# A change to a kernel

A Trainium2 kernel in raw Bass. Each change is traced through the code before it is run; then its result is given, and at the end why.

## The inputs

From the reference program:

~~~python
kernel_name = 'mk_gnn_preln_d1_gnn_r8_93fdd7'
_drawn_inputs = setup_inputs
def setup_inputs(seed: int=0):
    np.random.seed(seed)
    _w = jnp.asarray
    def _rec_inputs():
        import jax
        import jax.numpy as jnp
        _gk = jax.random.key(seed)
        x = -0.000202 + 1 * jax.random.normal(jax.random.fold_in(_gk, 1), (6250, 128), jnp.float32)
        _s = jax.random.randint(jax.random.fold_in(_gk, 2), (100000,), 0, 6250, jnp.int32)
        _d = jax.random.randint(jax.random.fold_in(_gk, 3), (100000,), 0, 6250, jnp.int32)
        _loop = jnp.arange(6250, dtype=jnp.int32)
        src = jnp.concatenate([_s, _d, _loop])
        dst = jnp.concatenate([_d, _s, _loop])
        _o = jnp.argsort(dst, stable=True)
        src = src[_o]
        dst = dst[_o]
        edge_type_3 = jax.random.randint(jax.random.fold_in(_gk, 12), (206250,), 0, 3, jnp.int32)
        node_type_3 = jax.random.randint(jax.random.fold_in(_gk, 13), (6250,), 0, 3, jnp.int32)
        return (x, src, dst, edge_type_3, node_type_3)
    x, src, dst, edge_type_3, node_type_3 = _rec_inputs()
    def _L0_gnn_setup():
        import jax, jax.numpy as jnp
        import numpy as np
        N_NODES = 6250
        N_EDGES = 100000
        D = 128
        T = 3
        NODE_IN = D + T * D
        key = jax.random.key(seed)
        ks = jax.random.split(key, 8)
        scale = 0.05
        return {'node_feature': jax.random.normal(ks[0], (N_NODES, D), jnp.float32), 'W_e': jax.random.normal(ks[1], (T, D, D), jnp.float32) * scale, 'b_e': jnp.zeros((T, D), jnp.float32), 'W_n': jax.random.normal(ks[2], (T, D, NODE_IN), jnp.float32) * scale, 'b_n': jnp.zeros((T, D), jnp.float32), 'edge_src': jax.random.randint(ks[3], (N_EDGES,), 0, N_NODES, jnp.int32), 'edge_dst': jax.random.randint(ks[4], (N_EDGES,), 0, N_NODES, jnp.int32), 'edge_type': jax.random.randint(ks[5], (N_EDGES,), 0, T, jnp.int32), 'node_type': jax.random.randint(ks[6], (N_NODES,), 0, T, jnp.int32)}
    _L0_gnn_all = _L0_gnn_setup()
    _L0_gnn_in = {k: v for k, v in _L0_gnn_all.items() if k in ('W_e', 'b_e', 'W_n', 'b_n')}
    del _L0_gnn_all
    return {'x': x, 'src': src, 'dst': dst, 'edge_type_3': edge_type_3, 'node_type_3': node_type_3, 'L0_gnn_W_e': _L0_gnn_in['W_e'], 'L0_gnn_b_e': _L0_gnn_in['b_e'], 'L0_gnn_W_n': _L0_gnn_in['W_n'], 'L0_gnn_b_n': _L0_gnn_in['b_n']}
def setup_inputs(seed=0):
    import zlib
    import numpy as np
    out = dict(_drawn_inputs(seed))
    spreads = {'L0_gnn_b_e': (0.0, 0.1), 'L0_gnn_b_n': (0.0, 0.1)}
    factors = {}
    for name, (base, spread) in spreads.items():
        noise = np.random.default_rng([zlib.crc32(name.encode()), seed]).standard_normal(out[name].shape)
        drawn = base * np.exp(spread * noise) if base else spread * noise
        out[name] = jnp.asarray(drawn.astype(out[name].dtype))
    for name, factor in factors.items():
        out[name] = (out[name] * factor).astype(out[name].dtype)
    return out
~~~

## The kernel

This version passes the check below. Parts that the changes do not touch are left out, as marked.

~~~python
import concourse.bass as bass
from concourse import mybir
from contextlib import ExitStack
F32 = mybir.dt.float32
I32 = mybir.dt.int32
BF16 = mybir.dt.bfloat16
F16 = mybir.dt.float16
ALU = mybir.AluOpType
ACT = mybir.ActivationFunctionType
AX_X = mybir.AxisListType.X
P = 128
T = 3
EPS = 1e-5
TPG = 4
GE = TPG * P
UN = 4
HN = 8
CHUNKS = (8, 24)
# ... lines 19 to 35 stand in the diff
MC = 7
SLOPE = 15.5
SLACK = 64
AHEAD = 72
def build(nc, x, src, dst, etype, ntype, w_e, b_e, w_n, b_n, out):
    N, D = x.shape
    E = src.shape[0]
    NB = -(-N // P)
    NF = N // P
    NR = N - NF * P
    NR16 = NR // 16 * 16
# ... lines 47 to 67 stand in the diff
    own_hT = nc.dram_tensor("own_hT", [NB, D, P], F32, kind="Internal").ap()
    D0, D1 = 1, NS - 8
    DENSE = [("build", k) for k in range(BG)]
# ... lines 71 to 75 left out
    EARLY = BG
    SIZE = {"build": 2, "prod": 3, "finish": 9}
    def dealt(finishing):
# ... lines 79 to 81 left out
        hand, at, room = {}, EARLY, 0.0
        for s in steps:
# ... lines 84 to 86 left out
                room -= SIZE[DENSE[z][0]]
                z += 1
            hand[s], at = DENSE[at:z], z
# ... lines 90 to 100 stand in the diff
            fin.append(max(ready[i] + 1, fin[-1] + 2 if fin else 0))
        return at, last, ready, order, fin
# ... lines 103 to 109 left out
    ADD_S, ADD_D, THROUGH = [], [], []
    n = 0
    for s in range(STEPS):
        if s < NS:
            n += 1
# ... lines 115 to 121 stand in the diff
        return [q for q in range(NQ) if LAST[q] + 1 == s]
    def turns_of(s):
        return [q for q in range(NQ) if LAST[q] + 1 == s]
# ... lines 125 to 141 left out
    with ExitStack() as ctx:
        def sb(name, shape, dt=F32):
            return ctx.enter_context(nc.sbuf_tensor(name, shape, dt))
        def sem(name):
            return ctx.enter_context(nc.semaphore(name))
        acc = sb("acc", [P, T, NA])
        nodes = acc[:, :, LEFT:LEFT + NB * P]
        flat = acc[:, :, :].rearrange("p t n -> p (t n)")
        mem = sb("mem", [P, NB * 3 * D // 2])
# ... lines 151 to 168 stand in the diff
                  for a in range(2)]
# ... lines 170 to 179 stand in the diff
        mid = sb("mid", [P, GB])
        bound = sb("bound", [P, GB])
        all_ok = sb("all_ok", [P, 1])
# ... lines 183 to 192 stand in the diff
        bias_p = spare[0:3, 3 * TD:5 * TD].rearrange("t (k o) -> t k o", k=2)
        bias_h = spare[0:3, 5 * TD:6 * TD].bitcast(BF16).rearrange("t (k o) -> t k o", k=2)
# ... lines 195 to 219 left out
        made = work[:, MC * D:MC * D + MC * 3 * D // 2].bitcast(BF16).rearrange("p (h v d) -> p h v d", h=MC, v=3)
        hT_own = work[:, 3 * MC * D:3 * MC * D + 4 * D].rearrange("p (s d) -> p s d", s=4)
# ... lines 222 to 228 stand in the diff
        psE = ps[4:6]
        psS = ps[0]
        psI = ps[1]
        psB = ps[2:5]
        psQ = ps[5:7]
        psF = ps[7]
        edges_in = sem("edges_in")
# ... lines 236 to 241 left out
        consts = sem("consts")
# ... lines 243 to 245 left out
        pads = sem("pads")
# ... lines 247 to 258 left out
        turn_t = sem("turn_t")
        turn_a = sem("turn_a")
        turn_d = sem("turn_d")
# ... lines 262 to 264 left out
        acc_zero = sem("acc_zero")
# ... lines 266 to 287 left out
        dhot_ok = sem("dhot_ok")
        d_build = sem("d_build")
        d_count = sem("d_count")
        d_prod = sem("d_prod")
        d_sum = sem("d_sum")
        d_turn = sem("d_turn")
# ... lines 294 to 324 left out
        SETS = "AAAAAADDDADADDA"
        IDX, LOW, KEY, PAIR, OK, TYP = 4, 6, 7, 9, 13, 14
# ... lines 327 to 334 stand in the diff
            return i % 2 == 0 or i < SHARED
        def set_sem(m):
            e = SETS[m]
            return turn_a if e == "A" else turn_d, SETS[:m + 1].count(e)
        block = ctx.enter_context(nc.Block())
        @block.sync
        def _(sp):
            for c in range(3):
                a, b = CUTS[c], min(CUTS[c + 1], NF)
                sp.dma_start(xb[:, a * D:b * D],
                             x[a * P:b * P, :].rearrange("(b p) d -> p b d", p=P)).then_inc(x_in[c], 16)
# ... lines 346 to 365 stand in the diff
                sp.dma_start(own_hT[i, :, :], hT[:, i % HN, :]).then_inc(hT_out[i % HN], 16)
                sp.wait_ge(tab_msg[i % UN], i // UN + 1)
                sp.dma_start(table[i * P:(i + 1) * P, :], msg[:, i % UN, :]).then_inc(tab_out[i % UN], 16)
                for k in range(i, min(i + 1, EDGE_LOADS)):
                    load_edges(k)
            for s in range(HN):
                sp.wait_ge(hT_out[s], 16 * len(range(s, NB, HN)))
            for s in range(UN):
                sp.wait_ge(tab_out[s], ROWS_OUT[s])
            def load_planes(m):
                if m >= 3:
                    sp.wait_ge(m_low, m - 2)
# ... lines 378 to 427 left out
            for a in range(4):
                sp.wait_ge(o_st[a], 16 * len(range(a, NB, 4)))
        @block.gpsimd
        def _(pool):
            pool.iota(iota_p, [[1, P]], base=0, channel_multiplier=0,
                      allow_small_or_imprecise_dtypes=True).then_inc(consts, 1)
# ... lines 434 to 448 stand in the diff
                pool.wait_ge(h_ok, CHUNKS[0] + k + 1)
                a = 5 * EW + k * GE
# ... lines 451 to 459 stand in the diff
            for g in range(NS):
                if g >= SLOTS:
                    pool.wait_ge(grp_mm, g - (SLOTS - 1))
                for u in range(TPG):
# ... lines 464 to 466 left out
                    ).then_inc(landed[g % SLOTS], 16)
            pool.wait_ge(ctl_ok, 1)
            rest = pool.value_load(flag[0:1, 0:1], min_val=0, max_val=1)
            with pool.If(rest > 0):
                pool.wait_ge(d_prod, NQ * MC)
                pool.wait_ge(grp_mm, NS)
                pool.wait_ge(d_build, 2 * NQ * BG)
                pool.iota(fb_iw, [[1, TD]], base=1, channel_multiplier=0,
                          allow_small_or_imprecise_dtypes=True).then_inc(fb_iota, 1)
                turns = pool.alloc_register("turns")
                pool.reg_mov(turns, 1)
                with pool.Fori(0, G) as r:
                    pool.wait_ge(fb_go, pool.snap(turns, min_val=1))
# ... lines 480 to 486 left out
        def _(pe):
            n = [0]
            def weight(a):
                if n[0] >= 2:
# ... lines 491 to 499 stand in the diff
                weight(we_raw[:, t, :])
            def tr(i):
                pe.wait_ge(h_ok, i + 1)
                pe.transpose(psT[i % 2][:, 0:P], h[:, i % UN, :], ident[:, :]).then_inc(h_t, 1)
# ... lines 504 to 516 left out
            def turn(m, n, cols):
                if m >= 2:
# ... lines 519 to 524 stand in the diff
                for b in range(n):
                    t = pe.matmul(psE[m % 2][0:1, b * P:(b + 1) * P], col(b), ident[:, :], start=True, stop=True)
                t.then_inc(turn_t, 1)
            def part(u):
                return slice(u * P, (u + 1) * P)
            pe.wait_ge(w_c, n[0])
            tr(0)
            for i in range(NB):
# ... lines 533 to 535 left out
                if i in TURN_AT:
# ... lines 537 to 545 left out
                    elif m < KEY:
                        pe.wait_ge(low_ok, 1)
                        row(m, GB, lambda b: lo[:, b:b + 1])
# ... lines 549 to 560 stand in the diff
            turn(TYP, 1, lambda t: nt_f)
            for k in range(UN):
                pe.wait_ge(tab_msg[k], len(range(k, NB, UN)))
            pe.wait_ge(*set_sem(OK))
            pe.wait_ge(*set_sem(TYP))
            def gathered(s):
                pe.wait_ge(landed[s % SLOTS], 16 * TPG * (s // SLOTS + 1))
                pe.wait_ge(hot_ok, s + 1)
                if s >= 1:
                    pe.wait_ge(acc_add, ADD_S[s - 1])
                to = psS[:, 0:T * WG].rearrange("p (t w) -> p t w", t=T)
                for u in range(TPG):
                    m = pe.matmul(to[:, :, OFF[u]:OFF[u] + WS], rows[:, s % SLOTS, u, :],
# ... lines 574 to 591 stand in the diff
                if c == 0:
                    pe.wait_ge(d_count, 2 * BG * (q + 1))
                    if q >= 2:
                        pe.wait_ge(acc_add, ADD_D[q - 2])
                if q == 0:
                    pe.wait_ge(m_low, c + 1)
# ... lines 598 to 611 stand in the diff
                if j >= 1:
                    pe.wait_ge(fin_ok, j)
# ... lines 614 to 663 left out
        def _(act):
# ... lines 665 to 683 left out
            def copy_t(i):
# ... lines 685 to 688 left out
                act.copy(hT[:, i % HN, :], psT[i % 2][:, 0:P]).then_inc(hT_ok, 1)
# ... lines 690 to 694 left out
            def take(m):
                act.wait_ge(turn_t, m + 1)
# ... lines 697 to 706 stand in the diff
            for t in range(T):
                weight(weT[:, t * D:(t + 1) * D], P)
            act.wait_ge(norm_ok, 1)
            norm(0)
            for i in range(NB):
                if i + 1 < NB:
                    if i + 1 in DEVIATE:
                        deviations(DEVIATE.index(i + 1) + 1)
                    if i + 1 in CHUNKS:
                        act.wait_ge(norm_ok, CHUNKS.index(i + 1) + 2)
# ... lines 717 to 723 left out
            act.wait_ge(turn_t, TYP + 1)
            act.copy(ntT[:, :], psE[TYP % 2][:, 0:NB]).then_inc(turn_a, 1)
            def counted(i):
# ... lines 727 to 737 stand in the diff
            def plane_mid(m):
                act.wait_ge(m_rest, m + 1)
                act.copy(planes[:, m * MC:(m + 1) * MC, 1, :], st[m % 3][:, :, :]).then_inc(m_mid, 1)
            def kept_top(k):
# ... lines 742 to 746 left out
                act.copy(made[:, :, 0, :], raw[:, :, :]).then_inc(k_top, 1)
# ... lines 748 to 810 left out
        def _(dve):
            c = [0]
            def link(ins):
                c[0] += 1
                ins.then_inc(dv, 1)
                dve.wait_ge(dv, c[0])
# ... lines 817 to 828 left out
            def three_rows(b, to):
                part, top = bias_p, bias_h
# ... lines 831 to 869 left out
            half = (CUTS[2] + CUTS[3]) // 2
            chunk_stats(CUTS[2], half, False)
# ... lines 872 to 923 stand in the diff
            iota_n = psI[:, 0:P]
            iota_b = iota_n[:, 0:T * WS].unsqueeze(1).to_broadcast(shape)
            def hot(s):
                if s >= 4:
                    dve.wait_ge(grp_mm, s - 3)
                dve.tensor_tensor(onehot[:, s % 4, :, :], iota_b, key[:, s, :].unsqueeze(2).to_broadcast(shape),
                                  ALU.is_equal).then_inc(hot_ok, 1)
# ... lines 931 to 945 stand in the diff
            def take_low():
# ... lines 947 to 965 stand in the diff
            take_low()
            take_key(0)
            relu(SHARED + 6)
            take_key(1)
            dve.wait_ge(turn_a, 1)
            own = wnT[:, 0, :].rearrange("p (t o) -> p t o", t=T)
# ... lines 972 to 977 left out
            dve.wait_ge(turn_a, SETS[:PAIR + 1].count("A"))
            dve.wait_ge(turn_d, SETS[:PAIR + 2].count("D"))
# ... lines 980 to 985 stand in the diff
            link(dve.tensor_reduce(rest_row[:, :], psE[OK % 2][0:1, 0:P], AX_X, ALU.min))
# ... lines 987 to 995 stand in the diff
                dve.tensor_tensor(there, sums_, there, ALU.add).then_inc(acc_add, 1)
            def add(s):
# ... lines 998 to 1016 stand in the diff
                dve.tensor_tensor(st[m % 3][:, :, :], st[m % 3][:, :, :], planes[:, m * MC:(m + 1) * MC, 0, :],
                                  ALU.subtract).then_inc(m_rest, 1)
            def plane_low(m):
                dve.wait_ge(m_mid, m + 1)
                dve.tensor_tensor(planes[:, m * MC:(m + 1) * MC, 2, :], st[m % 3][:, :, :],
                                  planes[:, m * MC:(m + 1) * MC, 1, :], ALU.subtract).then_inc(m_low, 1)
            def kept_rest(k):
                dve.wait_ge(k_top, k + 1)
                dve.tensor_tensor(raw[:, :, :], raw[:, :, :], made[:, :, 0, :], ALU.subtract).then_inc(k_rest, 1)
            def kept_low(k):
                dve.wait_ge(k_mid, k + 1)
                dve.tensor_tensor(made[:, :, 2, :], raw[:, :, :], made[:, :, 1, :], ALU.subtract).then_inc(k_low, 1)
            def finish(j):
# ... lines 1030 to 1032 left out
                for t in range(T):
                    if t:
                        dve.wait_ge(fin_part, (T - 1) * j + t)
                    dve.scalar_tensor_tensor(out=xr[:, j % 4, :], in0=psF[:, t * D:(t + 1) * D], scalar=mask[:, t, i:i + 1],
                                             in1=xr[:, j % 4, :], op0=ALU.mult, op1=ALU.add).then_inc(
                                                 fin_part if t < T - 1 else fin_ok, 1)
            assert (NB - 2) % 2 == 1 and T * WS <= P
            dve.wait_ge(hT_ok, NB - 1)
# ... lines 1041 to 1047 stand in the diff
            plane_rest(1)
            plane_low(0)
# ... lines 1050 to 1052 left out
            plane_low(2)
            dve.wait_ge(turn_a, SETS.count("A"))
# ... lines 1055 to 1061 stand in the diff
                coming = [i for kind, i in pieces(s + 1) if kind == "build"]
                for i in coming[:1]:
                    dense_hot(i)
# ... lines 1065 to 1148 left out
~~~

## The check

Each version is built for the chip and then run in the instruction-level simulator with its race detector on. The run must end, and the outputs must be finite and agree with the reference within bounds. A version can fail by a data race, a semaphore race, a deadlock, NaN or inf, wrong values, a read of memory that it has not written, or a refusal by the build. The simulator fills memory that was never written with NaN and refuses most reads of bytes that still belong to an earlier tile.

## Change 1, to the kernel above

~~~diff
--- before.py
+++ after.py
@@ -19,17 +19,27 @@
 DEVIATE = (7, 18)
 FAR = 1 << 20
 PAD_TYPE = -8000000
-BATCHES = 25
-BG = 6
+BATCHES = 23
+BW = 3
+BG = 2 * BW
+WT = 9
+WE = WT * P
 SLOTS = 6
 OFF = (0, 3, 9, 11)
 WID = (8, 8, 7, 9)
 WS = 9
 MID = 9
-LEFT = 12
 WG = 20
-HB = 50
-HH = HB // 2
+D_OFF = (0, 4, 8, 12, 18, 21, 25, 28, 31)
+D_WID = (9, 8, 8, 7, 6, 8, 8, 9, 9)
+D_WS = 9
+D_MID = 18
+MT = 4
+SL = 40
+PC = 10
+OWN = ((0, 1, 2, 3), (5, 6, 7, 8))
+LEFT = 20
+HB = 49
 HOTS = 3
 WIDE = 8
 WAKE = 10
@@ -47,21 +57,26 @@
     G = -(-E // GE)
     GF = E // GE
     ER = E - GF * GE
-    GB = -(-G // P)
     TD = T * D
-    ND = BATCHES * BG
-    NS = G - ND
-    GD = NS
+    NW = BATCHES * BW
+    GD = -(-(E - NW * WE) // GE)
+    NS = GD
+    E0 = GD * GE
+    WF = (E - E0) // WE
+    WR = E - E0 - WF * WE
     NQ = T * BATCHES
-    NA = LEFT + NB * P + WG
+    NA = LEFT + NB * P + SL
     NP = D // P + T
-    EW = GB * GE
     SB_ = 2
-    FIRST = (0, P, GD, GD + P)
-    COUNT = (P, GD - P, P, ND - P)
-    assert D == P and NR and ER and GF == G - 1 and GB == 4 and NB == MC * 7 and NB < HB
-    assert 5 * EW <= T * NA and SLOTS >= GB and OFF[-1] + WS == WG and BG * WG <= 128 and T * HB * WS < 2048
-    assert SLOPE * G * 1.0 <= N and P < GD <= 2 * P and P < ND <= 2 * P
+    GB = SB_ + 1
+    ES = SB_ * GE
+    EW = ES + WE
+    JT = HB * D_WS
+    COUNT = (P, GD - P)
+    assert D == P and NR and ER and GF == G - 1 and NB == MC * 7 and NB == HB
+    assert WF == NW - 1 and WR and NW <= P and BW * SL <= 128 and HB * PC <= 512 and max(D_WID) == D_WS
+    assert 5 * EW <= T * NA and EW % 4 == 0 and OFF[-1] + WS == WG and D_OFF[-1] + D_WS == SL and T * JT < 2048
+    assert LEFT >= D_MID and SLOPE * G * 1.0 <= N and P < GD <= 2 * P
     table = nc.dram_tensor("message_table", [NB * P, TD], F32, kind="Internal").ap()
     table_rows = table.rearrange("n (t d) -> (n t) d", t=T)
     kept_planes = nc.dram_tensor("kept_planes", [(T - 1) * MC, P, MC * 3 * D], BF16, kind="Internal").ap()
@@ -90,11 +105,15 @@
         return hand
     def touches(g, i):
         return SLOPE * g - SLACK - MID <= (i + 1) * P - 1 and SLOPE * g + AHEAD + WG > i * P
+    def wide_touches(w, i):
+        first = SLOPE * (GD + w * WE / GE)
+        return first - SLACK - D_MID <= (i + 1) * P - 1 and first + AHEAD + SL > i * P
     def plan(hand):
         at = {i: s for s in range(D0, D1 + 1) for kind, i in hand[s] if kind == "prod"}
         last = [at[q * MC + MC - 1] for q in range(NQ)]
-        done = list(range(GD)) + [last[NQ - BATCHES + k // BG] + 2 for k in range(ND)]
-        ready = [max(done[g] for g in range(G) if touches(g, i)) for i in range(NB)]
+        wide_done = [last[NQ - BATCHES + w // BW] + 2 for w in range(NW)]
+        ready = [max([g for g in range(GD) if touches(g, i)] + [wide_done[w] for w in range(NW) if wide_touches(w, i)])
+                 for i in range(NB)]
         order = sorted(range(NB), key=lambda i: (ready[i], i))
         fin = []
         for i in order:
@@ -115,7 +134,7 @@
             ADD_S.append(n)
         for q in range(NQ):
             if LAST[q] + 2 == s:
-                n += BG
+                n += BW
                 ADD_D.append(n)
         THROUGH.append(n)
     def sums_of(s):
@@ -151,18 +170,21 @@
         planes = mem[:, :].bitcast(BF16).rearrange("p (h v d) -> p h v d", h=NB, v=3)
         rows = sb("rows", [P, SLOTS, TPG, D])
         def prep(a, k):
-            return a[:, k * EW:(k + 1) * EW].rearrange("p (b j) -> p b j", b=GB)
+            return a[:, k * EW:(k + 1) * EW]
+        def near(a):
+            return a[:, 0:ES].rearrange("p (b j) -> p b j", b=SB_)
+        def far(a):
+            return a[:, ES:EW]
         e_src, e_dst, e_typ = (prep(flat, k).bitcast(I32) for k in range(3))
         e_rel, e_ok = (prep(flat, k) for k in (3, 4))
         e_idx = rows[:, 0:SB_, :, :].rearrange("p s u d -> p s (u d)")
         e_key = prep(mem, 0)
-        e_jlo = mem[:, EW:2 * EW].rearrange("p (a b j) -> p a b j", a=2, b=2)
-        e_hi = mem[:, 2 * EW:2 * EW + 2 * GE].rearrange("p (b j) -> p b j", b=2).bitcast(I32)
-        e_th = mem[:, 2 * EW + 2 * GE:3 * EW].rearrange("p (b j) -> p b j", b=2)
-        spare = mem[:, 3 * EW:]
-        AB = HB * BG * WG
-        JW = HB * sum(WID)
-        JAT = [HB * sum(WID[:u]) for u in range(TPG)]
+        e_jlo = mem[:, EW:EW + 2 * WE].rearrange("p (a j) -> p a j", a=2)
+        e_hi = mem[:, EW + 2 * WE:EW + 3 * WE].bitcast(I32)
+        spare = mem[:, EW + 3 * WE:]
+        AB = HB * BW * SL
+        JW = HB * max(sum(D_WID[u] for u in own) for own in OWN)
+        JAT = {u: HB * sum(D_WID[v] for v in own if v < u) for own in OWN for u in own}
         JB = max(AB, NB * D)
         arena = sb("arena", [P, JB + HOTS * JW // 2])
         counts = [arena[:, a * AB // 2:(a + 1) * AB // 2].bitcast(F16).rearrange("p (h c) -> p h c", h=HB)
@@ -170,10 +192,12 @@
         jhot = arena[:, JB:JB + HOTS * JW // 2].bitcast(BF16).rearrange("p (a j) -> p a j", a=HOTS)
         xb = arena[:, 0:NB * D]
         wn_raw = arena[:, NB * D:NB * D + T * NP * D].rearrange("p (t i) -> p t i", t=T)
-        lhot = sb("lhot", [P, HOTS, TPG, P], BF16)
+        lhot = sb("lhot", [P, HOTS, len(OWN[0]), P], BF16)
+        jmid = sb("jmid", [P, 2, HB * D_WID[MT]], BF16)
+        lmid = sb("lmid", [P, 2, P], BF16)
         onehot = sb("onehot", [P, 4, TPG, T * WS])
         iota_c = sb("iota_c", [P, 1])
-        iota_j = {w: sb(f"iota_j{w}", [P, HB * w], F16) for w in sorted(set(WID))}
+        iota_j = sb("iota_j", [P, HB * D_WS], F16)
         iota_l = sb("iota_l", [P, P], F16)
         ident = sb("ident", [P, P])
         lo = sb("lo", [P, GB])
@@ -183,10 +207,10 @@
         rest_row = sb("rest_row", [1, 1])
         idx = sb("idx", [P, NS, TPG], I32)
         key = sb("key", [P, GD, TPG], F16)
-        jkey = sb("jkey", [P, ND, TPG])
-        lkey = sb("lkey", [P, ND, TPG])
+        jkey = sb("jkey", [P, NW, WT])
+        lkey = sb("lkey", [P, NW, WT])
         col_s = sb("col_s", [1, -(-GD // 4) * 4], I32)
-        col_d = sb("col_d", [1, BATCHES, 8], I32)
+        col_d = sb("col_d", [1, BATCHES, 4], I32)
         flag = sb("flag", [1, 4], I32)
         we_raw = spare[:, 0:TD].rearrange("p (t i) -> p t i", t=T)
         bias = [spare[0:3, (1 + k) * TD:(2 + k) * TD] for k in range(2)]
@@ -222,7 +246,7 @@
         fb_h_own = work[:, 0:D]
         fb_hT_own = work[:, D:2 * D]
         xr = sb("xr", [P, 4, D])
-        slots = sb("slots", [BG * WG, 2, D])
+        slots = sb("slots", [BW * SL, 2, D])
         ps = [ctx.enter_context(nc.psum_tensor(f"ps{i}", [P, 512], F32)) for i in range(8)]
         psT = ps[0:2]
         psH = [ps[2], ps[3], ps[6], ps[7]]
@@ -327,8 +351,9 @@
         TURN_AT = (22, 24, 26, 28, 30, 32, 34, 36, 41, 42, 44, 45, 46)
         SHARED = 35
         ZEROES = -(-(T * NA - 5 * EW) // GE)
-        EDGE_LOADS = 3 * (GB + 1) + 1
+        EDGE_LOADS = 3 * (GB + 1)
         CUTS = (0,) + CHUNKS + (NB,)
+        PAIRS = (range(0, MT + 1), range(MT + 1, WT))
         def blk(i):
             return slice(i * D, (i + 1) * D)
         def act_has(i):
@@ -346,20 +371,18 @@
             sp.wait_ge(xpad, 1)
             sp.dma_start(xb[0:NR16, NF * D:NB * D], x[NF * P:NF * P + NR16, :]).then_inc(x_in[2], 16)
             sp.dma_start(xb[NR16:NR, NF * D:NB * D], x[NF * P + NR16:N, :]).then_inc(x_in[2], 16)
-            tail = COUNT[GB - 1] - 1
             def load_edges(k):
                 a, b = k // (GB + 1), k % (GB + 1)
-                to, e0 = ((e_dst, dst), (e_src, src), (e_typ, etype), (e_dst, dst))[a]
-                if a == T:
-                    sp.dma_start(to[tail:tail + 1, GB - 1, ER:GE],
-                                 e0[E - (GE - ER):E].rearrange("(r j) -> r j", r=1)).then_inc(edges_in, 16)
-                elif b == GB:
-                    sp.dma_start(to[tail:tail + 1, GB - 1, 0:ER],
-                                 e0[GF * GE:E].rearrange("(r j) -> r j", r=1)).then_inc(edges_in, 16)
+                to, e0 = ((e_dst, dst), (e_src, src), (e_typ, etype))[a]
+                if b < SB_:
+                    sp.dma_start(near(to)[0:COUNT[b], b, :], e0[b * P * GE:(b * P + COUNT[b]) * GE]
+                                 .rearrange("(r j) -> r j", j=GE)).then_inc(edges_in, 16)
+                elif b == SB_:
+                    sp.dma_start(far(to)[0:WF, :], e0[E0:E0 + WF * WE]
+                                 .rearrange("(r j) -> r j", j=WE)).then_inc(edges_in, 16)
                 else:
-                    n = COUNT[b] if b < GB - 1 else tail
-                    sp.dma_start(to[0:n, b, :], e0[FIRST[b] * GE:(FIRST[b] + n) * GE]
-                                 .rearrange("(r j) -> r j", j=GE)).then_inc(edges_in, 16)
+                    sp.dma_start(far(to)[WF:NW, 0:WR], e0[E0 + WF * WE:E]
+                                 .rearrange("(r j) -> r j", r=1)).then_inc(edges_in, 16)
             sp.wait_ge(pads, 3)
             for i in range(NB):
                 sp.wait_ge(hT_ok, i + 1)
@@ -434,15 +457,15 @@
             pool.iota(iota_c[:, :], [[0, 1]], base=0, channel_multiplier=1,
                       allow_small_or_imprecise_dtypes=True).then_inc(consts, 1)
             pool.memset(xb[:, NF * D:NB * D], 0.0).then_inc(xpad, 1)
-            pool.memset(e_src[:, 1:GB:2, :], 0).then_inc(pads, 1)
-            pool.memset(e_typ[:, 1:GB:2, :], PAD_TYPE).then_inc(pads, 1)
-            pool.memset(e_dst[:, 1:GB:2, :], FAR).then_inc(pads, 1)
-            for b in (0, 2):
-                pool.iota(bound[:, b:b + 2], [[P, 2]], base=FIRST[b], channel_multiplier=1,
-                          allow_small_or_imprecise_dtypes=True).then_inc(consts, 1)
-            for w in iota_j:
-                pool.iota(iota_j[w][:, :], [[1, HB * w]], base=1, channel_multiplier=0,
-                          allow_small_or_imprecise_dtypes=True).then_inc(consts, 1)
+            pool.memset(e_src[:, GE:EW], 0).then_inc(pads, 1)
+            pool.memset(e_typ[:, GE:EW], PAD_TYPE).then_inc(pads, 1)
+            pool.memset(e_dst[:, GE:EW], FAR).then_inc(pads, 1)
+            pool.iota(bound[:, 0:SB_], [[4 * P, SB_]], base=0, channel_multiplier=4,
+                      allow_small_or_imprecise_dtypes=True).then_inc(consts, 1)
+            pool.iota(bound[:, SB_:GB], [[0, 1]], base=4 * GD, channel_multiplier=WT,
+                      allow_small_or_imprecise_dtypes=True).then_inc(consts, 1)
+            pool.iota(iota_j[:, :], [[1, HB * D_WS]], base=1, channel_multiplier=0,
+                      allow_small_or_imprecise_dtypes=True).then_inc(consts, 1)
             pool.iota(iota_l[:, :], [[1, P]], base=1, channel_multiplier=0,
                       allow_small_or_imprecise_dtypes=True).then_inc(consts, 1)
             for k in range(ZEROES):
@@ -451,9 +474,9 @@
                 pool.memset(flat[:, a:min(a + GE, T * NA)], 0.0).then_inc(acc_zero, 1)
             for done, array in enumerate((1, 0, 3, 2, 4)):
                 pool.wait_ge(edge_done, done + 1)
-                for k in range(EW // GE):
-                    a = array * EW + k * GE
-                    pool.memset(flat[:, a:a + GE], 0.0).then_inc(acc_zero, 1)
+                for k in range(4):
+                    a = array * EW + k * EW // 4
+                    pool.memset(flat[:, a:a + EW // 4], 0.0).then_inc(acc_zero, 1)
             pool.wait_ge(turn_a, IDX + SB_)
             for s in range(UN):
                 pool.wait_ge(tab_out[s], ROWS_OUT[s])
@@ -491,9 +514,9 @@
                     pe.wait_ge(w_c, n[0] - 1)
                 pe.transpose(psT[n[0] % 2][:, 0:P], a, ident[:, :]).then_inc(w_t, 1)
                 n[0] += 1
-            pe.wait_ge(consts, 8)
+            pe.wait_ge(consts, 6)
             for k in range(WAKE):
-                pe.matmul(psE[k % 2][:, 0:HB * WIDE], iota_l[:, :], iota_j[WIDE][:, :], start=True, stop=True)
+                pe.matmul(psE[k % 2][:, 0:HB * WIDE], iota_l[:, :], iota_j[:, 0:HB * WIDE], start=True, stop=True)
             pe.wait_ge(ident_ok, 1)
             pe.wait_ge(we_in, 16)
             for t in range(T):
@@ -519,6 +542,12 @@
                     pe.wait_ge(*set_sem(m - 2))
                 for u in range(n):
                     t = pe.transpose(psE[m % 2][:, u * P:(u + 1) * P], cols(u), ident[:, :])
+                t.then_inc(turn_t, 1)
+            def turn_wide(m, a, tiles):
+                pe.wait_ge(*set_sem(m - 2))
+                for n, u in enumerate(tiles):
+                    t = pe.transpose(psE[m % 2][:, n * NW:(n + 1) * NW], e_jlo[0:NW, a, u * P:(u + 1) * P],
+                                     ident[0:NW, 0:NW])
                 t.then_inc(turn_t, 1)
             def row(m, n, col):
                 pe.wait_ge(*set_sem(m - 2))
@@ -549,12 +578,12 @@
                     elif m < PAIR:
                         if m == KEY:
                             pe.wait_ge(key_ok, 1)
-                        turn(m, TPG, lambda u: e_key[:, m - KEY, part(u)])
+                        turn(m, TPG, lambda u: near(e_key)[:, m - KEY, part(u)])
                     else:
                         if m == PAIR:
                             pe.wait_ge(jkey_ok, 1)
                         b, a = divmod(m - PAIR, 2)
-                        turn(m, TPG, lambda u: e_jlo[:, a, b, part(u)])
+                        turn_wide(m, a, PAIRS[b])
             pe.wait_ge(ok_all, 1)
             row(OK, 1, lambda b: all_ok[:, 0:1])
             pe.wait_ge(types_ok, 1)
@@ -574,18 +603,25 @@
                                   onehot[:, s % 4, u, :].rearrange("p (t w) -> p t w", t=T),
                                   start=(u == 0), stop=(u == TPG - 1), skip_group_check=True)
                 m.then_inc(grp_mm, 1)
+            def hots(i, u):
+                if u == MT:
+                    return lmid[:, i // 2 % 2, :], jmid[:, i // 2 % 2, :]
+                return lhot[:, i % HOTS, OWN[i % 2].index(u), :], jhot[:, i % HOTS, JAT[u]:JAT[u] + HB * D_WID[u]]
             def count(i):
                 pe.wait_ge(dhot_ok, i + 1)
-                for half in range(2):
-                    m = 2 * i + half
+                for part in range(2):
+                    m = 2 * i + part
                     if m >= 3:
                         pe.wait_ge(d_count, m - 2)
-                    to = psB[m % 3][:, 0:HH * WG].rearrange("p (h w) -> p h w", w=WG)
-                    for u in range(TPG):
-                        a = JAT[u] + half * HH * WID[u]
-                        t = pe.matmul(to[:, :, OFF[u]:OFF[u] + WID[u]], lhot[:, i % HOTS, u, 0:P],
-                                      jhot[:, i % HOTS, a:a + HH * WID[u]],
-                                      start=(u == 0), stop=(u == TPG - 1), skip_group_check=True)
+                    low = (2 * (i % 2) + part) * PC
+                    tiles = [u for u in range(WT) if D_OFF[u] < low + PC and D_OFF[u] + D_WID[u] > low]
+                    to = psB[m % 3][:, 0:HB * PC].rearrange("p (h w) -> p w h", w=PC)
+                    for u in tiles:
+                        a, z = max(D_OFF[u], low), min(D_OFF[u] + D_WID[u], low + PC)
+                        rows_hot, cols_hot = hots(i, u)
+                        t = pe.matmul(to[:, a - low:z - low, :], rows_hot,
+                                      cols_hot[:, HB * (a - D_OFF[u]):HB * (z - D_OFF[u])],
+                                      start=(u == tiles[0]), stop=(u == tiles[-1]), skip_group_check=True)
                     t.then_inc(d_build, 1)
             def product(i):
                 q, c = divmod(i, MC)
@@ -598,14 +634,14 @@
                 elif q % BATCHES == 0:
                     pe.wait_ge(plane_in[c], 16 * (q // BATCHES))
                 for e in range(MC):
-                    m = pe.matmul(psQ[q % 2][0:BG * WG, 0:3 * D], counts[q % 2][:, c * MC + e, :],
+                    m = pe.matmul(psQ[q % 2][0:BW * SL, 0:3 * D], counts[q % 2][:, c * MC + e, :],
                                   planes[:, c * MC + e, :, :].rearrange("p v d -> p (v d)"), start=(c + e == 0),
                                   stop=(c == MC - 1 and e == MC - 1))
                 m.then_inc(d_prod, 1)
             def turn_slots(q):
                 pe.wait_ge(d_sum, q + 1)
-                pe.transpose(psQ[q % 2][:, 3 * D:3 * D + BG * WG], slots[:, q % 2, :],
-                             ident[0:BG * WG, 0:BG * WG]).then_inc(d_turn, 1)
+                pe.transpose(psQ[q % 2][:, 3 * D:3 * D + BW * SL], slots[:, q % 2, :],
+                             ident[0:BW * SL, 0:BW * SL]).then_inc(d_turn, 1)
             def finish(j):
                 i = ORDER[j]
                 pe.wait_ge(hT_ld[j % 4], 16 * (j // 4 + 1))
@@ -697,10 +733,14 @@
                 if m < IDX:
                     act.copy(wnT[:, m, :], psE[m % 2][:, 0:TD]).then_inc(turn_a, 1)
                     return
-                b, to = (m - IDX, idx) if m < LOW else ((m - PAIR) // 2, jkey)
-                n = COUNT[b] if m < LOW else COUNT[SB_ + b]
-                act.copy(to[:, b * P:b * P + n, :].rearrange("p g u -> p u g"),
-                         psE[m % 2][:, :].rearrange("p (u g) -> p u g", u=TPG)[:, :, 0:n]).then_inc(turn_a, 1)
+                if m < LOW:
+                    b = m - IDX
+                    act.copy(idx[:, b * P:b * P + COUNT[b], :].rearrange("p g u -> p u g"),
+                             psE[m % 2][:, :].rearrange("p (u g) -> p u g", u=TPG)[:, :, 0:COUNT[b]]).then_inc(turn_a, 1)
+                    return
+                tiles = PAIRS[(m - PAIR) // 2]
+                act.copy(jkey[:, :, tiles[0]:tiles[-1] + 1].rearrange("p g u -> p u g"),
+                         psE[m % 2][:, 0:len(tiles) * NW].rearrange("p (u g) -> p u g", g=NW)).then_inc(turn_a, 1)
             act.wait_ge(zeroed, 2)
             act.activation(warm[:, :], eps[:, 0:1], ACT.Sqrt, bias=zero[:, 0:1])
             deviations(0)
@@ -727,11 +767,12 @@
                 q, k = divmod(i, BG)
                 if k == 0 and q >= 2:
                     act.wait_ge(d_prod, (q - 1) * MC)
-                for half in range(2):
-                    m = 2 * i + half
+                for part in range(2):
+                    m = 2 * i + part
+                    a = (2 * k + part) * PC
                     act.wait_ge(d_build, m + 1)
-                    act.copy(counts[q % 2][:, half * HH:(half + 1) * HH, k * WG:(k + 1) * WG],
-                             psB[m % 3][:, 0:HH * WG].rearrange("p (h w) -> p h w", w=WG)).then_inc(d_count, 1)
+                    act.copy(counts[q % 2][:, :, a:a + PC],
+                             psB[m % 3][:, 0:HB * PC].rearrange("p (h w) -> p h w", w=PC)).then_inc(d_count, 1)
             def plane_top(m):
                 act.wait_ge(m_in[m % 3], 16 * (m // 3 + 1))
                 act.copy(planes[:, m * MC:(m + 1) * MC, 0, :], st[m % 3][:, :, :]).then_inc(m_top, 1)
@@ -872,52 +913,62 @@
             inverses(1)
             chunk_stats(half, CUTS[3])
             def parts(a, u):
-                return a[:, :, u * P:(u + 1) * P]
-            sp_b = slice(0, SB_)
-            de_b = slice(SB_, GB)
+                return near(a)[:, :, u * P:(u + 1) * P]
+            def tile(a, u):
+                return far(a)[:, u * P:(u + 1) * P]
+            def level(a):
+                return a[:, 0:SB_].unsqueeze(2)
             dve.wait_ge(edges_in, 16 * EDGE_LOADS)
-            dve.wait_ge(consts, 8)
-            dve.scalar_tensor_tensor(out=e_idx, in0=e_src[:, sp_b, :], scalar=float(T), in1=e_typ[:, sp_b, :],
+            dve.wait_ge(consts, 6)
+            dve.scalar_tensor_tensor(out=e_idx, in0=near(e_src), scalar=float(T), in1=near(e_typ),
                                      op0=ALU.mult, op1=ALU.add).then_inc(idx_ok, 1)
-            link(dve.tensor_reduce(mid[:, :], parts(e_dst, 2), AX_X, ALU.min))
-            link(dve.tensor_reduce(lo[:, :], e_dst, AX_X, ALU.min))
+            dve.tensor_reduce(mid[:, 0:SB_], parts(e_dst, 2), AX_X, ALU.min)
+            dve.tensor_reduce(mid[:, SB_:GB], tile(e_dst, MT), AX_X, ALU.min)
+            dve.tensor_reduce(lo[:, 0:SB_], near(e_dst), AX_X, ALU.min)
+            link(dve.tensor_reduce(lo[:, SB_:GB], far(e_dst), AX_X, ALU.min))
             inverses(2)
-            link(dve.scalar_tensor_tensor(out=lo[:, :], in0=mid[:, :], scalar=float(MID), in1=lo[:, :],
+            dve.scalar_tensor_tensor(out=lo[:, 0:SB_], in0=mid[:, 0:SB_], scalar=float(MID), in1=lo[:, 0:SB_],
+                                     op0=ALU.subtract, op1=ALU.min)
+            link(dve.scalar_tensor_tensor(out=lo[:, SB_:GB], in0=mid[:, SB_:GB], scalar=float(D_MID), in1=lo[:, SB_:GB],
                                           op0=ALU.subtract, op1=ALU.min))
             dve.sem_inc(low_ok, 1)
-            link(dve.tensor_scalar(bound[:, :], bound[:, :], SLOPE, float(SLACK), ALU.mult, ALU.subtract))
+            link(dve.tensor_scalar(bound[:, :], bound[:, :], SLOPE / 4, float(SLACK), ALU.mult, ALU.subtract))
             link(dve.tensor_tensor(mid[:, :], lo[:, :], bound[:, :], ALU.subtract))
             link(dve.tensor_scalar(mid[:, :], mid[:, :], float(SLACK + AHEAD), float(FAR), ALU.is_gt, ALU.mult))
             link(dve.tensor_tensor(bound[:, :], bound[:, :], mid[:, :], ALU.add))
             for u in range(TPG):
                 dve.scalar_tensor_tensor(out=parts(e_rel, u), in0=parts(e_dst, u), scalar=float(OFF[u]),
-                                         in1=lo[:, :].unsqueeze(2).to_broadcast([P, GB, P]),
+                                         in1=level(lo).to_broadcast([P, SB_, P]),
                                          op0=ALU.subtract, op1=ALU.subtract)
-            link(dve.tensor_tensor(e_key, e_dst, bound[:, :].unsqueeze(2).to_broadcast([P, GB, GE]), ALU.is_ge))
+            for u in range(WT):
+                dve.scalar_tensor_tensor(out=tile(e_rel, u), in0=tile(e_dst, u), scalar=float(D_OFF[u]),
+                                         in1=lo[:, SB_:GB].to_broadcast([P, P]), op0=ALU.subtract, op1=ALU.subtract)
+            dve.tensor_tensor(near(e_key), near(e_dst), level(bound).to_broadcast([P, SB_, GE]), ALU.is_ge)
+            link(dve.tensor_tensor(far(e_key), far(e_dst), bound[:, SB_:GB].to_broadcast([P, WE]), ALU.is_ge))
             dve.sem_inc(edge_done, 1)
             link(dve.scalar_tensor_tensor(out=e_ok, in0=e_rel, scalar=0.0, in1=e_key, op0=ALU.is_ge, op1=ALU.mult))
             for u in range(TPG):
-                m = dve.scalar_tensor_tensor(out=parts(e_ok, u), in0=parts(e_rel, u), scalar=float(WID[u]),
-                                             in1=parts(e_ok, u), op0=ALU.is_lt, op1=ALU.mult)
+                dve.scalar_tensor_tensor(out=parts(e_ok, u), in0=parts(e_rel, u), scalar=float(WID[u]),
+                                         in1=parts(e_ok, u), op0=ALU.is_lt, op1=ALU.mult)
+            for u in range(WT):
+                m = dve.scalar_tensor_tensor(out=tile(e_ok, u), in0=tile(e_rel, u), scalar=float(D_WID[u]),
+                                             in1=tile(e_ok, u), op0=ALU.is_lt, op1=ALU.mult)
             link(m)
-            link(dve.scalar_tensor_tensor(out=e_key[:, sp_b, :], in0=e_typ[:, sp_b, :], scalar=float(WS),
-                                          in1=e_rel[:, sp_b, :], op0=ALU.mult, op1=ALU.add))
-            dve.scalar_tensor_tensor(out=e_key[:, sp_b, :], in0=e_key[:, sp_b, :], scalar=1.0, in1=e_ok[:, sp_b, :],
+            link(dve.scalar_tensor_tensor(out=near(e_key), in0=near(e_typ), scalar=float(WS),
+                                          in1=near(e_rel), op0=ALU.mult, op1=ALU.add))
+            dve.scalar_tensor_tensor(out=near(e_key), in0=near(e_key), scalar=1.0, in1=near(e_ok),
                                      op0=ALU.add, op1=ALU.mult).then_inc(key_ok, 1)
-            link(dve.tensor_scalar(e_hi, e_src[:, de_b, :], 7, None, ALU.arith_shift_right))
-            link(dve.scalar_tensor_tensor(out=e_jlo[:, 1, :, :], in0=e_hi, scalar=-float(P), in1=e_src[:, de_b, :],
+            link(dve.tensor_scalar(e_hi, far(e_src), 7, None, ALU.arith_shift_right))
+            dve.scalar_tensor_tensor(out=e_jlo[:, 1, :], in0=e_hi, scalar=-float(P), in1=far(e_src),
+                                     op0=ALU.mult, op1=ALU.add)
+            link(dve.scalar_tensor_tensor(out=e_jlo[:, 0, :], in0=far(e_typ), scalar=float(JT), in1=e_hi,
                                           op0=ALU.mult, op1=ALU.add))
             dve.sem_inc(edge_done, 1)
-            link(dve.scalar_tensor_tensor(out=e_th, in0=e_typ[:, de_b, :], scalar=float(HB), in1=e_hi,
+            link(dve.scalar_tensor_tensor(out=e_jlo[:, 0, :], in0=far(e_rel), scalar=float(HB), in1=e_jlo[:, 0, :],
                                           op0=ALU.mult, op1=ALU.add))
-            for u in range(TPG):
-                m = dve.scalar_tensor_tensor(out=e_jlo[:, 0, :, u * P:(u + 1) * P], in0=parts(e_th, u),
-                                             scalar=float(WID[u]), in1=parts(e_rel[:, de_b, :], u),
-                                             op0=ALU.mult, op1=ALU.add)
-            link(m)
             dve.sem_inc(edge_done, 1)
-            link(dve.scalar_tensor_tensor(out=e_jlo[:, 0, :, :], in0=e_jlo[:, 0, :, :], scalar=1.0,
-                                          in1=e_ok[:, de_b, :], op0=ALU.add, op1=ALU.mult))
+            link(dve.scalar_tensor_tensor(out=e_jlo[:, 0, :], in0=e_jlo[:, 0, :], scalar=1.0,
+                                          in1=far(e_ok), op0=ALU.add, op1=ALU.mult))
             dve.sem_inc(jkey_ok, 1)
             three_rows(1, bn_3[:, :])
             shape = [P, TPG, T * WS]
@@ -931,15 +982,24 @@
             def dense_hot(i):
                 q, k = divmod(i, BG)
                 t, b = divmod(q, BATCHES)
-                g = b * BG + k
+                w, side = b * BW + k // 2, k % 2
                 if i >= HOTS:
                     dve.wait_ge(d_build, 2 * (i - HOTS + 1))
-                for u in range(TPG):
-                    w = WID[u]
-                    dve.tensor_scalar(jhot[:, i % HOTS, JAT[u]:JAT[u] + HB * w], iota_j[w][:, :],
-                                      float(t * HB * w), jkey[:, g, u:u + 1], ALU.add, ALU.is_equal)
-                dve.tensor_tensor(lhot[:, i % HOTS, :, :], (iota_l[:, :] if i < 2 else iota_n).unsqueeze(1).to_broadcast([P, TPG, P]),
-                                  lkey[:, g, :].unsqueeze(2).to_broadcast([P, TPG, P]), ALU.is_equal).then_inc(dhot_ok, 1)
+                def column_hot(to, u):
+                    dve.tensor_scalar(to, iota_j[:, 0:HB * D_WID[u]], float(t * JT), jkey[:, w, u:u + 1],
+                                      ALU.add, ALU.is_equal)
+                numbers = iota_l[:, :] if i < 2 else iota_n
+                for u in OWN[side]:
+                    column_hot(jhot[:, i % HOTS, JAT[u]:JAT[u] + HB * D_WID[u]], u)
+                if side == 0:
+                    column_hot(jmid[:, i // 2 % 2, :], MT)
+                    dve.tensor_tensor(lmid[:, i // 2 % 2, :], numbers, lkey[:, w, MT:MT + 1].to_broadcast([P, P]),
+                                      ALU.is_equal)
+                u = OWN[side][0]
+                full = [P, len(OWN[side]), P]
+                dve.tensor_tensor(lhot[:, i % HOTS, :, :], numbers.unsqueeze(1).to_broadcast(full),
+                                  lkey[:, w, u:u + len(OWN[side])].unsqueeze(2).to_broadcast(full),
+                                  ALU.is_equal).then_inc(dhot_ok, 1)
             def taken(m, to, n):
                 dve.wait_ge(turn_t, m + 1)
                 return to.rearrange("p g u -> p u g"), psE[m % 2][:, :].rearrange("p (u g) -> p u g", u=TPG)[:, :, 0:n]
@@ -947,19 +1007,21 @@
                 dve.wait_ge(turn_t, LOW + 1)
                 got = psE[LOW % 2]
                 dve.tensor_scalar(col_s[:, 0:GD], got[0:1, 0:GD], float(LEFT), None, ALU.add)
-                dve.tensor_scalar(col_d[:, :, 0:BG], got[0:1, 2 * P:2 * P + ND].rearrange("p (b k) -> p b k", k=BG),
+                dve.tensor_scalar(col_d[:, :, 0:BW], got[0:1, SB_ * P:SB_ * P + NW].rearrange("p (b k) -> p b k", k=BW),
                                   float(LEFT), None, ALU.add).then_inc(turn_d, 1)
             def take_key(b):
-                dve.tensor_copy(*taken(KEY + b, key[:, FIRST[b]:FIRST[b] + COUNT[b], :], COUNT[b])).then_inc(turn_d, 1)
+                dve.tensor_copy(*taken(KEY + b, key[:, b * P:b * P + COUNT[b], :], COUNT[b])).then_inc(turn_d, 1)
             def take_low_bits(b):
-                n = COUNT[SB_ + b]
-                to, at = taken(PAIR + 2 * b + 1, lkey[:, b * P:b * P + n, :], n)
-                dve.tensor_scalar(to, at, 1.0, None, ALU.add).then_inc(turn_d, 1)
+                m, tiles = PAIR + 2 * b + 1, PAIRS[b]
+                dve.wait_ge(turn_t, m + 1)
+                dve.tensor_scalar(lkey[:, :, tiles[0]:tiles[-1] + 1].rearrange("p g u -> p u g"),
+                                  psE[m % 2][:, 0:len(tiles) * NW].rearrange("p (u g) -> p u g", g=NW),
+                                  1.0, None, ALU.add).then_inc(turn_d, 1)
             relu(SHARED)
             link(dve.scalar_tensor_tensor(out=e_ok, in0=e_typ, scalar=0.0, in1=e_ok, op0=ALU.is_lt, op1=ALU.max))
             dve.sem_inc(edge_done, 1)
             relu(SHARED + 2)
-            link(dve.tensor_reduce(all_ok[:, :], e_ok.rearrange("p b j -> p (b j)"), AX_X, ALU.min))
+            link(dve.tensor_reduce(all_ok[:, :], e_ok, AX_X, ALU.min))
             dve.sem_inc(ok_all, 1)
             dve.sem_inc(edge_done, 1)
             relu(SHARED + 4)
@@ -980,6 +1042,8 @@
             dense_hot(0)
             relu(SHARED + 12)
             take_low_bits(1)
+            dve.wait_ge(turn_a, SETS[:PAIR + 3].count("A"))
+            dve.wait_ge(turn_d, SETS[:PAIR + 4].count("D"))
             dense_hot(1)
             assert SHARED + 12 == NB - 2
             dve.wait_ge(turn_t, OK + 1)
@@ -987,9 +1051,9 @@
             dve.tensor_scalar(flag[:, 0:1], rest_row[:, :], -1.0, 1.0, ALU.mult, ALU.add).then_inc(ctl_ok, 1)
             dve.sem_inc(turn_d, 1)
             cols = [dve.alloc_register(f"col{k}") for k in range(4)]
-            dense_cols = [dve.alloc_register(f"dense_col{k}") for k in range(8)]
-            def at_col(reg):
-                return bass.ds(dve.snap(reg, min_val=0, max_val=NA - WG), WG)
+            dense_cols = [dve.alloc_register(f"dense_col{k}") for k in range(4)]
+            def at_col(reg, width):
+                return bass.ds(dve.snap(reg, min_val=0, max_val=NA - width), width)
             def add_to(there, sums_, count):
                 if count > 1:
                     dve.wait_ge(acc_add, count - 1)
@@ -998,19 +1062,19 @@
                 if s % 4 == 0:
                     dve.load(cols, col_s[0:1, s:s + 4])
                 dve.wait_ge(grp_mm, s + 1)
-                add_to(acc[:, :, at_col(cols[s % 4])], psS[:, 0:T * WG].rearrange("p (t w) -> p t w", t=T), ADD_S[s])
+                add_to(acc[:, :, at_col(cols[s % 4], WG)], psS[:, 0:T * WG].rearrange("p (t w) -> p t w", t=T), ADD_S[s])
             def dense_add(q):
                 t, b = divmod(q, BATCHES)
                 dve.load(dense_cols, col_d[0:1, b, :])
                 dve.wait_ge(d_turn, q + 1)
-                for k in range(BG):
-                    add_to(acc[:, t, at_col(dense_cols[k])], psQ[q % 2][:, 3 * D + k * WG:3 * D + (k + 1) * WG],
-                           ADD_D[q] - BG + k + 1)
+                for k in range(BW):
+                    add_to(acc[:, t, at_col(dense_cols[k], SL)], psQ[q % 2][:, 3 * D + k * SL:3 * D + (k + 1) * SL],
+                           ADD_D[q] - BW + k + 1)
             def dense_sum(q):
                 dve.wait_ge(d_prod, (q + 1) * MC)
                 if q >= 2:
                     dve.wait_ge(d_turn, q - 1)
-                dve.tensor_reduce(slots[:, q % 2, :], psQ[q % 2][0:BG * WG, 0:3 * D].rearrange("p (v d) -> p d v", v=3),
+                dve.tensor_reduce(slots[:, q % 2, :], psQ[q % 2][0:BW * SL, 0:3 * D].rearrange("p (v d) -> p d v", v=3),
                                   AX_X, ALU.add).then_inc(d_sum, 1)
             def plane_rest(m):
                 dve.wait_ge(m_top, m + 1)
@@ -1041,7 +1105,6 @@
             link(dve.tensor_copy(iota_n, iota_l[:, :]))
             dense_hot(2)
             hot(0)
-            dve.wait_ge(turn_a, SETS[:PAIR + 3].count("A"))
             dense_hot(3)
             plane_rest(0)
             dense_hot(4)
@@ -1055,7 +1118,7 @@
             for t in range(T):
                 m = dve.tensor_scalar(mask[:, t, :], ntT[:, :], float(t), None, ALU.is_equal)
             link(m)
-            dve.wait_ge(acc_zero, ZEROES + 5 * EW // GE)
+            dve.wait_ge(acc_zero, ZEROES + 5 * 4)
             for s in range(STEPS):
                 if s + 1 < NS:
                     hot(s + 1)
~~~

### Trace

1. Hunks in order.
 - Constants: BATCHES 23, BW 3, BG 6, WT 9, WE 1152, tables D_OFF/D_WID, MT 4, SL 40, PC 10, LEFT 20, HB 49.
 - Sizes: NW, GD, E0, WF, WR, EW, JT, COUNT, asserts.
 - `plan`: `wide_touches`, `wide_done`; ADD_D steps by BW.
 - Layout of `flat`, `mem`, `arena`; new `jmid`, `lmid`, one `iota_j`; `jkey`, `lkey`, `col_d` resized.
 - SP edge loads (12); Pool pads, iotas (`consts` 6), zeroing in quarters.
 - PE `turn_wide`, `hots`, `count`, `product`, `turn_slots`; ACT `take`, `counted`.
 - DVE edge preparation, `dense_hot`, `take_*`, `dense_add`, moved `turn_a` wait, `acc_zero` total.

2. Sizes. G=403. NW=69 and 69·1152=79488; (206250−79488)/512 rounds up to GD=248. E0=126976, leaving 79274 = 68·1152+938, so WF=68=NW−1 and WR=938. EW=2176, 5·EW=10880 ≤ 3·6332. OFF ends at 20, D_OFF at 31+9=40, BW·SL=120, HB·PC=490, T·JT=1323, LEFT 20 ≥ 18, 15.5·403=6246.5 ≤ 6250. Every printed assert holds.

3. Loads. Near b=0 takes 128 rows, b=1 takes 120 rows to group 248; far takes rows 0–67 and row 68 columns 0–937. That is 4 per array, 12 in all, matching `EDGE_LOADS = 3 * (GB + 1)`. Is anything unread left NaN? The pads memset columns GE:EW and b=0 fills all 128 rows, so every byte is written; `sp.wait_ge(pads, 3)` orders the overlap.

4. `consts`. iota_p, iota_c, two `bound`, `iota_j`, `iota_l` give 6; both printed waits say 6. `bound` holds 4g near and 4·248+9p far; times 3.875 gives 15.5·g with g advancing 2.25 a wide slot. Exact.

5. DVE edge chain. The reduces into `mid` and `lo` end in a link, so the next pair reads settled values. The near `lo` update is followed by the linked far update, and VectorE is strict FIFO. `e_rel`, then both `e_key` halves, the last linked, precede the `e_ok` read. `e_hi` is linked before both `e_jlo` writes read it. `edge_done` 1 follows the last e_dst read, 2 the last e_src read, 3 the last e_rel read, 4 the last e_typ read, 5 the `all_ok` reduce. Pool zeroes arrays 1,0,3,2,4 in that order, so no live bytes are cleared. Its count is 16+20, and `ZEROES + 5 * 4` agrees.

6. Pad lanes. Row 68 has real edges in tile 4 (columns 512–639), so `mid` is real. Pad dst is FAR, rel is far above D_WID, ok becomes 0, and `(x + 1)*0` gives key 0, matching no iota starting at 1. The later `e_typ < 0` max sets ok for the flag only. Pads neither count nor raise the flag.

7. Do real edges fit? Anchor rel 18 at edge 512; 33 edges a node. Tile 0 is near 2.5–6.4 in 0–8, tile 3 ends at or below 18 in 12–18, tile 4 spans about 5 nodes in 18–23, tile 8 near 33.5–37.4 in 31–39. Rare misses would raise `flag` and enter the unchanged fallback, mostly unprinted.

8. Turned tiles. `turn_wide` transposes [69,128] with ident[0:69,0:69] into [128,69]; five tiles take 345 columns of one bank, four take 276. m=9 and 11 belong to ACT (SETS 'A'), 10 and 12 to DVE. `jkey[:, w, u]` holds edge u·128+p of slot w. Each turn waits `set_sem(m - 2)`, so the bank is free.

9. `dense_hot(0)` needs tiles 0–4, PAIRS[0]: `turn_a` 7 and `turn_d` 4 cover m=9,10. `dense_hot(1)` needs 5–8: the added waits are `turn_a` 8 and `turn_d` 5, covering m=11,12. Could waiting here for ACT deadlock? DVE has already issued relu(47), its last, and PE's OK turn itself waits set 11, which DVE awaits next anyway. The new wait asks nothing new of ACT. The exact line of ACT's take(11) is left out.

10. Hot columns. jkey−1 = rel·49 + type·441 + hi; the tile's iota covers 49·width values and adds t·441. Slicing from `HB * (a - D_OFF[u])` gives rel-major, block-minor order, matching output view "p (h w) -> p w h". Side 0: part 0 uses tiles 0,1,2; part 1 uses 1,2,3,4. Side 1: part 2 uses 4,5,6,7; part 3 uses 6,7,8. `OWN` and MT supply each. Does each ten-column strip get fully written? Columns 0–9, 10–19, 20–29, 30–39 are all covered by those tiles.

11. Start flags. Only the first tile of a bank has start; the Trainium skill's "PSUM — Partial Sum Buffer" states that start clears the bits of the whole bank in the quadrants, after which unmarked columns are overwritten and marked ones added. Overlapping tiles therefore sum correctly, with one group in the bank.

12. Buffer reuse. `jmid` slot i//2%2 is read by counts i and i+1. dense_hot(4) rewrites slot 0 after `d_build` ≥ 2·(4−2)=4, which is counts 0 and 1 complete. At i=412 the wait is 820, counts to 409, and slot 0 was last used by 408 and 409. jhot slot i%3 waits on count i−3. Ordered.

13. Arena. JW=49·34=1666, jhot is 2499 words after JB=6272; counts take 5880 ≤ 6272; wn_raw's 1536 fits inside the jhot span and is turned before dense_hot(0). `spare` starts at 5632 and holds 3776 words, larger than before.

14. Counting. `counted` writes (2k+part)·10, i.e. 40·slot+rel, up to 120. `product` output is 120×384, the turned slots 384–503 of the bank. Final builds: 2·69·6=828, the fallback's wait. `d_count` 12(q+1) agrees.

15. Adds. `col_d[:, :, 0:3]` is written, but `dve.load(dense_cols, col_d[0:1, b, :])` loads four. Is entry 3 unwritten? Formerly entries 6 and 7 of eight were loaded without any write in `take_low`; any initialisation is in omitted lines. The fourth register is never used, so it affects no address. Starts satisfy lo+20 ≥ 2 and ≤ 6269 < NA−40=6292.

16. `plan`: dense window is first−64−18 to first+72+40, as `wide_touches` states; `w // BW` reaches 22. The line that sets STEPS is left out.

17. Space grows about 0.5 KB (acc +336, arena +396, jmid and lmid +1688, iota_j −1518, col_d −432, others small). The total cannot be formed from printed lines.

18. No fault found. The riskiest new access is the shared `jmid`/`lmid` pair, closed by `dve.wait_ge(d_build, 2 * (i - HOTS + 1))`. Remaining risk is in omitted lines, space and the fourth col_d word. A pass is forecast.

Verdict before the run: it passes the check (chance of passing: 83 in 100).

### Result

The version passed the check.

## Why change 1 passed

A near version deadlocked:

~~~text
DeadlockException: Deadlock detected!
simulate(): machine quiescent with 25 timeline(s) still parked — deadlock:
  core 0 I-14791: parked on SemWait { wait: SyncWait { sync_type: semaphore, id: 158, ant_name: Some("m_rest"), wait_mode: sem_ge_imm, wait_value: Some(4), wait_reg: None }, receive_overhead_ns: 8 }
  core 0 I-17042: parked on SemWait { wait: SyncWait { sync_type: semaphore, id: 132, ant_name: Some("acc_zero"), wait_mode: sem_ge_imm, wait_value: Some(37), wait_reg: None }, receive_overhead_ns: 7 }
[cut]
~~~

From that version to this one:

~~~diff
--- before.py
+++ after.py
@@ -1119,5 +1119,5 @@
                 m = dve.tensor_scalar(mask[:, t, :], ntT[:, :], float(t), None, ALU.is_equal)
             link(m)
-            dve.wait_ge(acc_zero, ZEROES + 5 * EW // GE)
+            dve.wait_ge(acc_zero, ZEROES + 5 * 4)
             for s in range(STEPS):
                 if s + 1 < NS:
~~~

The easiest place to break is the count behind `dve.wait_ge(acc_zero, ...)`. This change moves `EW` off a multiple of `GE`: `EW` was 4·512 = 2048 and is now 2·512 + 1152 = 2176. Pool now clears each of the five arrays with `for k in range(4):`, in pieces of `EW // 4` = 544. That gives 20 increments.

The rest of the accumulator is 3·6332 − 10880 = 8116 elements, so `ZEROES` = 16. Pool therefore raises `acc_zero` to 36 in all. `ZEROES + 5 * 4` is 36 and is met.

The near version kept `ZEROES + 5 * EW // GE`. Here 10880 // 512 = 21, so the wait asks for 37, the value printed for I-17042. No printed increment supplies a 37th. In the old kernel 5·2048 // 512 = 20, so the same expression was exact.

The parked wait on `m_rest` for 4 is likely ACT's `plane_mid(3)`. The printed DVE lines before the stuck wait raise `m_rest` through `plane_rest`, and later calls likely stand in the step loop behind it. That loop is partly left out.

The deciding rule comes from code and message: a `wait_ge` above the total of all increments never passes. The four quarters cover all 2176 columns, so nothing is left uncleared.

The trace in hindsight. The forecast was right. Step 5 decided it: "Its count is 16+20, and `ZEROES + 5 * 4` agrees", recounted as 36.

Step 9 rested on ACT's left-out order around take(11), and step 15 on an unprinted initialisation of the fourth `col_d` word. Steps 7, 16 and 17 rested on the data's statistics, omitted lines and a space total that could not be formed. The passing run settles all of these but whether the real edges fit (step 7), for the build and the simulator; a chip run is not run. The closing step named `jmid`/`lmid` as the riskiest access; its wait, 820 at i=412, is correct.

To carry over. When a buffer size stops being a multiple of the chunk that a clearing loop used, recount the loop's increments and every wait derived from the old size, floor divisions included.
